# First version of a three-block graph-transformer kernel (attention, feed-forward, attention) with hand-placed semaphores

A Trainium2 kernel in raw Bass, reviewed for correctness before it was run.

## The reference

~~~python
import numpy as np
import jax
import jax.numpy as jnp
def _softmax(x, axis=-1):
    return jax.nn.softmax(x, axis=axis)
def _gelu(x):
    return jax.nn.gelu(x, approximate=True)
def _silu(x):
    return jax.nn.silu(x)
def _sigmoid(x):
    return jax.nn.sigmoid(x)
def _layernorm(x, axis=-1, eps=1e-05):
    m = jnp.mean(x, axis=axis, keepdims=True)
    v = jnp.var(x, axis=axis, keepdims=True)
    return (x - m) / jnp.sqrt(v + eps)
def _scatter_add(tgt, idx, src, axis=0):
    return tgt.at[idx].add(src)
def _segment_sum(src, seg, n):
    return jax.ops.segment_sum(src, seg, n)
kernel_name = 'mk_adj_resnorm_d2_adj_r2_83e2f4'
def setup_inputs(seed: int=0):
    np.random.seed(seed)
    _w = jnp.asarray
    def _rec_inputs():
        import jax
        import jax.numpy as jnp
        _gk = jax.random.key(seed)
        x = -0.0001538 + 1 * jax.random.normal(jax.random.fold_in(_gk, 1), (16, 512, 384), jnp.float32)
        _a = jax.random.bernoulli(jax.random.fold_in(_gk, 2), 0.0078125, (16, 512, 512))
        _a = jnp.logical_or(_a, jnp.swapaxes(_a, -1, -2))
        _a = jnp.logical_or(_a, jnp.eye(512, dtype=bool))
        _af = _a.astype(jnp.float32)
        _af = _af * jax.random.uniform(jax.random.fold_in(_gk, 3), (16, 512, 512), jnp.float32, 0.05, 5.06092)
        adj = _af
        return (x, adj)
    x, adj = _rec_inputs()
    def _L0_gnn_setup():
        import jax, jax.numpy as jnp
        import numpy as np
        D_MODEL = 384
        NHEADS = 8
        D_FF = 1536
        B, N = (8, 512)
        EPS = 1e-06
        def _rmsnorm(x, alpha, gamma):
            x = x * jax.lax.rsqrt(jnp.mean(x * x, axis=-1, keepdims=True) + EPS)
            return alpha * x + gamma
        key = jax.random.key(seed)
        ks = jax.random.split(key, 10)
        d, f = (D_MODEL, D_FF)
        s = 1.0 / np.sqrt(d)
        inp = {'x': jax.random.normal(ks[0], (B, N, d), dtype=jnp.float32), 'attn_bias': jax.random.normal(ks[1], (B, N, N), dtype=jnp.float32), 'wq': jax.random.normal(ks[2], (d, d), dtype=jnp.float32) * s, 'bq': jnp.zeros((d,), jnp.float32), 'wk': jax.random.normal(ks[3], (d, d), dtype=jnp.float32) * s, 'bk': jnp.zeros((d,), jnp.float32), 'wv': jax.random.normal(ks[4], (d, d), dtype=jnp.float32) * s, 'bv': jnp.zeros((d,), jnp.float32), 'wo': jax.random.normal(ks[5], (d, d), dtype=jnp.float32) * s, 'bo': jnp.zeros((d,), jnp.float32), 'w1': jax.random.normal(ks[6], (d, f), dtype=jnp.float32) * s, 'b1': jnp.zeros((f,), jnp.float32), 'w2': jax.random.normal(ks[7], (f, d), dtype=jnp.float32) * (1.0 / np.sqrt(f)), 'b2': jnp.zeros((d,), jnp.float32), 'alpha1': jnp.ones((d,), jnp.float32), 'gamma1': jnp.ones((d,), jnp.float32), 'alpha2': jnp.ones((d,), jnp.float32), 'gamma2': jnp.ones((d,), jnp.float32)}
        return inp
    _L0_gnn_all = _L0_gnn_setup()
    _L0_gnn_in = {k: v for k, v in _L0_gnn_all.items() if k in ('wq', 'bq', 'wk', 'bk', 'wv', 'bv', 'wo', 'bo', 'w1', 'b1', 'w2', 'b2', 'alpha1', 'gamma1', 'alpha2', 'gamma2')}
    del _L0_gnn_all
    def _L1_gnn_setup():
        import jax, jax.numpy as jnp
        import numpy as np
        NUM_HEADS = 12
        HIDDEN = 384
        HEAD = HIDDEN // NUM_HEADS
        B, N = (16, 256)
        key = jax.random.key(seed)
        ks = jax.random.split(key, 9)
        s = 0.02
        return {'x': jax.random.normal(ks[0], (B, N, HIDDEN), jnp.float32), 'spatial_encoding': jax.random.normal(ks[1], (B, N, N), jnp.float32), 'edge_encoding': jax.random.normal(ks[2], (B, N, N), jnp.float32), 'Wq': jax.random.normal(ks[3], (HIDDEN, HIDDEN), jnp.float32) * s, 'Wk': jax.random.normal(ks[4], (HIDDEN, HIDDEN), jnp.float32) * s, 'Wv': jax.random.normal(ks[5], (HIDDEN, HIDDEN), jnp.float32) * s, 'bv': jax.random.normal(ks[6], (HIDDEN,), jnp.float32) * s, 'Wo': jax.random.normal(ks[7], (HIDDEN, HIDDEN), jnp.float32) * s, 'bo': jax.random.normal(ks[8], (HIDDEN,), jnp.float32) * s}
    _L1_gnn_all = _L1_gnn_setup()
    _L1_gnn_in = {k: v for k, v in _L1_gnn_all.items() if k in ('Wq', 'Wk', 'Wv', 'bv', 'Wo', 'bo')}
    del _L1_gnn_all
    return {'x': x, 'adj': adj, 'L0_gnn_wq': _L0_gnn_in['wq'], 'L0_gnn_bq': _L0_gnn_in['bq'], 'L0_gnn_wk': _L0_gnn_in['wk'], 'L0_gnn_bk': _L0_gnn_in['bk'], 'L0_gnn_wv': _L0_gnn_in['wv'], 'L0_gnn_bv': _L0_gnn_in['bv'], 'L0_gnn_wo': _L0_gnn_in['wo'], 'L0_gnn_bo': _L0_gnn_in['bo'], 'L0_gnn_w1': _L0_gnn_in['w1'], 'L0_gnn_b1': _L0_gnn_in['b1'], 'L0_gnn_w2': _L0_gnn_in['w2'], 'L0_gnn_b2': _L0_gnn_in['b2'], 'L0_gnn_alpha1': _L0_gnn_in['alpha1'], 'L0_gnn_gamma1': _L0_gnn_in['gamma1'], 'L0_gnn_alpha2': _L0_gnn_in['alpha2'], 'L0_gnn_gamma2': _L0_gnn_in['gamma2'], 'L1_gnn_Wq': _L1_gnn_in['Wq'], 'L1_gnn_Wk': _L1_gnn_in['Wk'], 'L1_gnn_Wv': _L1_gnn_in['Wv'], 'L1_gnn_bv': _L1_gnn_in['bv'], 'L1_gnn_Wo': _L1_gnn_in['Wo'], 'L1_gnn_bo': _L1_gnn_in['bo']}
def reference(x, adj, L0_gnn_wq, L0_gnn_bq, L0_gnn_wk, L0_gnn_bk, L0_gnn_wv, L0_gnn_bv, L0_gnn_wo, L0_gnn_bo, L0_gnn_w1, L0_gnn_b1, L0_gnn_w2, L0_gnn_b2, L0_gnn_alpha1, L0_gnn_gamma1, L0_gnn_alpha2, L0_gnn_gamma2, L1_gnn_Wq, L1_gnn_Wk, L1_gnn_Wv, L1_gnn_bv, L1_gnn_Wo, L1_gnn_bo):
    import jax
    import jax.numpy as jnp
    def _L0_gnn_ref(x, attn_bias, wq, bq, wk, bk, wv, bv, wo, bo, w1, b1, w2, b2, alpha1, gamma1, alpha2, gamma2):
        import jax, jax.numpy as jnp
        import numpy as np
        D_MODEL = 384
        NHEADS = 8
        D_FF = 1536
        B, N = (8, 512)
        EPS = 1e-06
        def _rmsnorm(x, alpha, gamma):
            x = x * jax.lax.rsqrt(jnp.mean(x * x, axis=-1, keepdims=True) + EPS)
            return alpha * x + gamma
        b, n, d = x.shape
        h = NHEADS
        dh = d // h
        scaling = dh ** (-0.5)
        def split_heads(t):
            return t.reshape(b, n, h, dh).transpose(0, 2, 1, 3)
        q = split_heads(x @ wq + bq)
        k = split_heads(x @ wk + bk)
        v = split_heads(x @ wv + bv)
        scores = jnp.einsum('bhqd,bhkd->bhqk', q, k) * scaling
        scores = scores + attn_bias[:, None, :, :]
        attn = jax.nn.softmax(scores, axis=-1)
        ctx = jnp.einsum('bhij,bhjd->bhid', attn, v)
        ctx = ctx.transpose(0, 2, 1, 3).reshape(b, n, d)
        attn_out = ctx @ wo + bo
        x = _rmsnorm(x + attn_out, alpha1, gamma1)
        ff = jax.nn.silu(x @ w1 + b1) @ w2 + b2
        x = _rmsnorm(x + ff, alpha2, gamma2)
        return x
    def _L1_gnn_ref(x, spatial_encoding, edge_encoding, Wq, Wk, Wv, bv, Wo, bo):
        import jax, jax.numpy as jnp
        import numpy as np
        NUM_HEADS = 12
        HIDDEN = 384
        HEAD = HIDDEN // NUM_HEADS
        B, N = (16, 256)
        b, n, h = x.shape
        scale = jnp.asarray(HIDDEN, x.dtype) ** (-0.5)
        q = (x @ Wq.T).reshape(b, n, NUM_HEADS, HEAD)
        k = (x @ Wk.T).reshape(b, n, NUM_HEADS, HEAD)
        v = (x @ Wv.T + bv).reshape(b, n, NUM_HEADS, HEAD)
        bias = (spatial_encoding + edge_encoding)[:, None]
        scores = jnp.einsum('bqhd,bkhd->bhqk', q, k) * scale + bias
        row_nonzero = jnp.any(scores != 0, axis=-1, keepdims=True)
        scores = jnp.where(row_nonzero, scores, -jnp.inf)
        p = jax.nn.softmax(scores, axis=-1)
        p = jnp.nan_to_num(p)
        out = jnp.einsum('bhqk,bkhd->bqhd', p, v).reshape(b, n, h)
        return out @ Wo.T + bo
    x = _layernorm(x + _L0_gnn_ref(x, adj, L0_gnn_wq, L0_gnn_bq, L0_gnn_wk, L0_gnn_bk, L0_gnn_wv, L0_gnn_bv, L0_gnn_wo, L0_gnn_bo, L0_gnn_w1, L0_gnn_b1, L0_gnn_w2, L0_gnn_b2, L0_gnn_alpha1, L0_gnn_gamma1, L0_gnn_alpha2, L0_gnn_gamma2), axis=-1)
    x = _layernorm(x + _L1_gnn_ref(x, adj, adj, L1_gnn_Wq, L1_gnn_Wk, L1_gnn_Wv, L1_gnn_bv, L1_gnn_Wo, L1_gnn_bo), axis=-1)
    return x
_drawn_inputs = setup_inputs
def setup_inputs(seed=0):
    import zlib
    import numpy as np
    out = dict(_drawn_inputs(seed))
    spreads = {'L0_gnn_bq': (0.0, 0.8),
     'L0_gnn_bk': (0.0, 0.8),
     'L0_gnn_bv': (0.0, 0.1),
     'L0_gnn_bo': (0.0, 0.1),
     'L0_gnn_b1': (0.0, 0.34),
     'L0_gnn_b2': (0.0, 0.1),
     'L0_gnn_alpha1': (1.0, 0.2),
     'L0_gnn_gamma1': (1.0, 0.2),
     'L0_gnn_alpha2': (1.0, 0.2),
     'L0_gnn_gamma2': (1.0, 0.2)}
    factors = {'L1_gnn_Wq': 8.0, 'L1_gnn_Wk': 8.0, 'L1_gnn_bv': 6.312, 'L1_gnn_bo': 2.998}
    for name, (base, spread) in spreads.items():
        noise = np.random.default_rng([zlib.crc32(name.encode()), seed]).standard_normal(out[name].shape)
        drawn = base * np.exp(spread * noise) if base else spread * noise
        out[name] = jnp.asarray(drawn.astype(out[name].dtype))
    for name, factor in factors.items():
        out[name] = (out[name] * factor).astype(out[name].dtype)
    return out
~~~

## The kernel

A first version; none has passed the check yet.

The kernel runs two biased-attention layers and one SiLU feed-forward layer over 16 batches, each as its own block with one hand-written program per engine. Every fp32 matmul is split into float32r high and low halves, so that three or four products recover close to fp32 accuracy. A PSUM ring, double-buffered SBUF tiles and counting semaphores with per-trip offsets let the five engines overlap. Residuals and both norms are fused into the tail of each block.

~~~python
from contextlib import ExitStack
import concourse.bass as bass
from concourse import mybir
P = 128
ALU = mybir.AluOpType
ACT = mybir.ActivationFunctionType
F32 = mybir.dt.float32
F32R = mybir.dt.float32r
RMS_EPS = 1e-6
LN_EPS = 1e-5
class Layer:
    def __init__(self, name, heads, dim, passes, adj_factor, rms, guard):
        self.name, self.H, self.dh, self.passes = name, heads, dim, passes
        self.adj_factor, self.rms, self.guard = adj_factor, rms, guard
        D = heads * dim
        self.rows = 2 * dim if passes == 2 else 4 * dim
        self.lo_at = 64 if dim > 32 else 32
        self.per_tile = 2 if dim > 32 else 4
        self.row_step = P // self.per_tile
        self.NT = heads // self.per_tile
        self.wo_pieces = [(h // self.per_tile, (h % self.per_tile) * self.row_step, dim, h * dim) for h in range(heads)]
        self.pieces = []
        for m in range(D // P):
            at, out = m * P, []
            while at < (m + 1) * P:
                h = at // dim
                n = min((h + 1) * dim, (m + 1) * P) - at
                out.append((at - m * P, n, h, at - h * dim))
                at += n
            self.pieces.append(out)
        if passes == 2:
            self.q_to = [(0, 0, 0), (1, 0, dim)]
            self.k_to = [(0, 1, 0), (1, 1, dim), (1, 2, 0), (0, 2, dim)]
        else:
            self.q_to = [(0, 0, 0), (0, 0, dim), (1, 0, 2 * dim), (1, 0, 3 * dim)]
            self.k_to = [(0, 1, 0), (1, 1, dim), (0, 1, 2 * dim), (1, 1, 3 * dim)]
        self.stacks = 1 + len({s for _, s, _ in self.k_to})
def attention_layer(nc, L, x, adj, w, ident_d, out):
    B, N, D = x.shape
    H, dh, NT, M3, QT = L.H, L.dh, L.NT, D // P, N // P
    SCALE = (float(dh) ** -0.5) if L.rms else (float(D) ** -0.5)
    q_scale = SCALE / L.adj_factor
    HALF = QT // 2
    XT, QK, VV, SS = 0, M3, M3 + 2 * M3, M3 + 2 * M3 + QT
    OO = SS + QT * H
    R = OO + QT
    RING = 3
    def prior(n):
        if n >= RING:
            return n - RING
        return max(m for m in range(R) if m % RING == n) - R
    n_copies = [sum(len(L.pieces[m]) * len(to) for m in range(M3)) * 16 for to in (L.q_to, L.k_to)]
    def copied(to, which, m):
        return sum(len(L.pieces[k]) * len(to) for k in range(m)) * 16
    with ExitStack() as ctx:
        def sb(name, shape, dt=F32):
            return ctx.enter_context(nc.sbuf_tensor(f"{L.name}_{name}", shape, dt))
        def sem(name):
            return ctx.enter_context(nc.semaphore(f"{L.name}_{name}"))
        wq_h, wk_h, wv_h = (sb(n, [P, M3, D], F32R) for n in ("wq_h", "wk_h", "wv_h"))
        wq_l, wk_l, wv_l = (sb(n, [P, M3, D], F32R) for n in ("wq_l", "wk_l", "wv_l"))
        wo_h, wo_l = sb("wo_h", [P, NT, D], F32R), sb("wo_l", [P, NT, D], F32R)
        bq, bk = sb("bq", [P, M3]), sb("bk", [P, M3])
        bv_row, bo_row = sb("bv_row", [P, D]), sb("bo_row", [P, D])
        al_row, ga_row = (sb("al_row", [P, D]), sb("ga_row", [P, D])) if L.rms else (None, None)
        ident = sb("ident", [P, P])
        minus_half = sb("minus_half", [P, QT])
        adj_sb = sb("adj", [P, QT, N])
        x_in = sb("x_in", [P, QT, D])
        at_h, at_l = sb("at_h", [P, 4, N], F32R), sb("at_l", [P, 4, N], F32R)
        ctx_f = sb("ctx_f", [P, 4, N])
        qk_half = sb("qk_half", [P, 2, 2, N], F32R)
        stack = sb("stack", [P, L.stacks, H, N], F32R)
        v_f = sb("v_f", [P, 2, D])
        v_hl = sb("v_hl", [P, QT, H, 2 * L.lo_at], F32R)
        probs = sb("probs", [P, 2, QT, N])
        neg_s = sb("neg_s", [P, 2, N])
        neg_max, row_sum, row_abs, row_inv = (sb(n, [P, 2, QT]) for n in ("neg_max", "row_sum", "row_abs", "row_inv"))
        pt_h, pt_l = sb("pt_h", [P, QT, N], F32R), sb("pt_l", [P, QT, N], F32R)
        ctx_lo = sb("ctx_lo", [dh, N])
        y = sb("y", [P, QT, D])
        stat = sb("stat", [P, QT, 6])
        mean_var = sb("mean_var", [P, QT, 2])
        spread, rstd = sb("spread", [P, QT]), sb("rstd", [P, QT])
        ring = ctx.enter_context(nc.psum_tensor(f"{L.name}_ring", [P, RING, N], F32))
        pt_ps = ctx.enter_context(nc.psum_tensor(f"{L.name}_pt_ps", [P, 2, HALF, N], F32))
        pv_ps = ctx.enter_context(nc.psum_tensor(f"{L.name}_pv_ps", [P, N], F32))
        const_in, consts_set, w_hi, w_lo, bias_set = (sem(n) for n in ("const_in", "consts_set", "w_hi", "w_lo", "bias_set"))
        norm_begun = sem("norm_begun")
        x_loaded, adj_loaded, x_kept = sem("x_loaded"), sem("adj_loaded"), sem("x_kept")
        bank_full = sem("bank_full")
        xt_hi, xt_lo = sem("xt_hi"), sem("xt_lo")
        qk_hi, qk_lo = sem("qk_hi"), sem("qk_lo")
        q_copied, k_copied = sem("q_copied"), sem("k_copied")
        v_sum, v_hi, v_lo = sem("v_sum"), sem("v_hi"), sem("v_lo")
        s_ready, p_exp, inv_made, inv_ready, p_norm = (sem(n) for n in ("s_ready", "p_exp", "inv_made", "inv_ready", "p_norm"))
        pt_full, pt_hi, pt_lo = sem("pt_full"), sem("pt_hi"), sem("pt_lo")
        pv_full, ctx_part, ctx_done = sem("pv_full"), sem("ctx_part"), sem("ctx_done")
        ctx_hi, ctx_lo_done = sem("ctx_hi"), sem("ctx_lo_done")
        y_bias, y_res, y_stat, spread_made, rstd_ready, y_scaled, y_ready, y_stored = (
            sem(n) for n in ("y_bias", "y_res", "y_stat", "spread_made", "rstd_ready", "y_scaled", "y_ready", "y_stored"))
        block = ctx.enter_context(nc.Block())
        raw = {"wq": probs[:, 0].rearrange("p a b -> p (a b)")[:, 0:M3 * D].rearrange("p (a b) -> p a b", a=M3),
               "wk": probs[:, 1].rearrange("p a b -> p (a b)")[:, 0:M3 * D].rearrange("p (a b) -> p a b", a=M3),
               "wv": y[:, 0:M3, :],
               "wo": ctx_f[:, :, :].rearrange("p a b -> p (a b)")[:, 0:NT * D].rearrange("p (a b) -> p a b", a=NT)}
        by_head = lambda ap: ap.rearrange("p (h d) -> p h d", h=H)
        v_his = [v_hl[:, t, :, 0:dh] for t in range(QT)]
        v_los = [v_hl[:, t, :, L.lo_at:L.lo_at + dh] for t in range(QT)]
        n_const = 3 + len(L.wo_pieces) + 3 + (2 if L.rms else 0) + (2 if L.rms else 0)
        halves = [("wq", wq_h, wq_l), ("wk", wk_h, wk_l), ("wv", wv_h, wv_l), ("wo", wo_h, wo_l)]
        x_t = x.rearrange("b (t p) d -> b p t d", p=P)
        adj_t = adj.rearrange("b (t p) n -> b p t n", p=P)
        out_t = out.rearrange("b (t p) d -> b p t d", p=P)
        @block.sync
        def _(sp):
            sp.wait_ge(consts_set, 1)
            for name in ("wq", "wk", "wv"):
                sp.dma_start(raw[name], w[name].rearrange("(t p) n -> p t n", p=P)).then_inc(const_in, 16)
            for tile, row, n, r0 in L.wo_pieces:
                sp.dma_start(raw["wo"][row:row + n, tile, :], w["wo"][r0:r0 + n, :]).then_inc(const_in, 16)
            sp.dma_start(bv_row[:], w["bv"]).then_inc(const_in, 16)
            sp.dma_start(bo_row[:], w["bo"]).then_inc(const_in, 16)
            sp.dma_start(ident[:], ident_d).then_inc(const_in, 16)
            if L.rms:
                sp.dma_start(bq[:], w["bq"]).then_inc(const_in, 16)
                sp.dma_start(bk[:], w["bk"]).then_inc(const_in, 16)
                sp.dma_start(al_row[:], w["alpha"]).then_inc(const_in, 16)
                sp.dma_start(ga_row[:], w["gamma"]).then_inc(const_in, 16)
            sp.dma_start(x_in[:], x_t[0]).then_inc(x_loaded, 16)
            sp.dma_start(adj_sb[:], adj_t[0]).then_inc(adj_loaded, 16)
            sp.wait_ge(w_lo, len(halves))
            def batch(i, last):
                sp.wait_ge(x_loaded, i * 16 + 16)
                sp.wait_ge(y_stored, i * 16 + 16)
                sp.dma_start(y[:], x_in[:]).then_inc(x_kept, 16)
                for m in range(M3):
                    for which, (to, done) in enumerate(((L.q_to, q_copied), (L.k_to, k_copied))):
                        sp.wait_ge(qk_lo, i * (2 * M3) + (2 * m + which + 1))
                        for row, n, h, d in L.pieces[m]:
                            for half, s, first in to:
                                sp.dma_start(stack[first + d:first + d + n, s, h, :].bitcast(F32),
                                             qk_half[row:row + n, which, half, :].bitcast(F32)).then_inc(done, 16)
                if not last:
                    sp.wait_ge(bank_full, i * R + M3)
                    sp.wait_ge(x_kept, i * 16 + 16)
                    sp.dma_start(x_in[:], x_t[i + 1]).then_inc(x_loaded, 16)
                    sp.wait_ge(s_ready, i * (QT * H) + QT * H)
                    sp.dma_start(adj_sb[:], adj_t[i + 1]).then_inc(adj_loaded, 16)
                sp.wait_ge(y_ready, i * QT + QT)
                sp.dma_start(out_t[i], y[:]).then_inc(y_stored, 16)
            with sp.Fori(0, B - 1) as i:
                batch(i, False)
            batch(B - 1, True)
            sp.wait_ge(y_stored, B * 16 + 16)
        @block.gpsimd
        def _(pool):
            pool.memset(ctx_f[:], 0.0).then_inc(consts_set, 1)
            pool.memset(v_hl[:].bitcast(F32), 0.0).then_inc(consts_set, 1)
            pool.memset(minus_half[:], -0.5).then_inc(consts_set, 1)
            if not L.rms:
                pool.memset(bq[:], 0.0).then_inc(consts_set, 1)
                pool.memset(bk[:], 0.0).then_inc(consts_set, 1)
            pool.wait_ge(consts_set, 3 if L.rms else 5)
            with pool.Fori(0, B) as i:
                pool.wait_ge(x_kept, i * 16 + 16)
                for t in range(QT):
                    pool.tensor_tensor(out=y[:, t], in0=y[:, t], in1=bo_row[:], op=ALU.add).then_inc(y_bias, 1)
                for h in range(H):
                    pool.wait_ge(inv_ready, i * H + (h + 1))
                    pool.sem_inc(norm_begun, 1)
                    for t in range(QT):
                        pool.tensor_scalar(out=probs[:, h % 2, t], in0=probs[:, h % 2, t],
                                           scalar1=row_inv[:, h % 2, t:t + 1], scalar2=1.0,
                                           op0=ALU.mult, op1=ALU.mult).then_inc(p_norm, 1)
                pool.wait_ge(spread_made, i + 1)
                pool.tensor_tensor(out=rstd[:], in0=spread[:], in1=minus_half[:], op=ALU.pow).then_inc(rstd_ready, 1)
        def split_by_act(act):
            act.wait_ge(const_in, 16 * n_const)
            for name, hi, lo in halves:
                act.activation(hi[:], raw[name], ACT.Copy, scale=q_scale if name == "wq" else 1.0).then_inc(w_hi, 1)
        @block.scalar
        def _(act):
            split_by_act(act)
            if L.rms:
                act.activation(bq[:], bq[:], ACT.Copy, scale=q_scale).then_inc(bias_set, 1)
                act.wait_ge(bias_set, 1)
            with act.Fori(0, B) as i:
                for d in range(M3):
                    act.wait_ge(bank_full, i * R + (XT + d + 1))
                    act.activation(at_h[:, d], ring[:, (XT + d) % RING], ACT.Copy).then_inc(xt_hi, 1)
                for m in range(M3):
                    for which, (bias, to, done) in enumerate(((bq, L.q_to, q_copied), (bk, L.k_to, k_copied))):
                        n = QK + 2 * m + which
                        act.wait_ge(bank_full, i * R + (n + 1))
                        if m:
                            act.wait_ge(done, i * n_copies[which] + copied(to, which, m))
                        act.activation(qk_half[:, which, 0], ring[:, n % RING], ACT.Identity,
                                       bias=bias[:, m:m + 1]).then_inc(qk_hi, 1)
                for t in range(QT):
                    act.wait_ge(v_sum, i * QT + (t + 1))
                    act.activation(v_his[t], by_head(v_f[:, t % 2]), ACT.Copy).then_inc(v_hi, 1)
                def exps(h):
                    for t in range(QT):
                        act.wait_ge(s_ready, i * (QT * H) + (QT * h + t + 1))
                        if h >= 2 and t == 0:
                            act.wait_ge(pt_full, i * (2 * H) + 2 * (h - 1))
                        e = act.activation(probs[:, h % 2, t], neg_s[:, t % 2], ACT.Exp, scale=-1.0,
                                           bias=neg_max[:, h % 2, t:t + 1], accum_out=row_sum[:, h % 2, t:t + 1])
                        if L.guard:
                            e = act.activation(neg_s[:, t % 2], neg_s[:, t % 2], ACT.Abs,
                                               accum_out=row_abs[:, h % 2, t:t + 1])
                        e.then_inc(p_exp, 1)
                def ctx_tile(c):
                    act.wait_ge(ctx_done, i * H + (c + 1) * L.per_tile)
                    act.activation(at_h[:, c], ctx_f[:, c], ACT.Copy).then_inc(ctx_hi, 1)
                exps(0)
                for h in range(H + 1):
                    if h + 1 < H:
                        exps(h + 1)
                    if h >= 1:
                        act.wait_ge(pv_full, i * H + h)
                        act.activation(ctx_lo[:], pv_ps[L.lo_at:L.lo_at + dh], ACT.Copy).then_inc(ctx_part, 1)
                    if h < H:
                        for f in range(2):
                            act.wait_ge(pt_full, i * (2 * H) + (2 * h + f + 1))
                            act.activation(pt_h[:, HALF * f:HALF * f + HALF], pt_ps[:, f], ACT.Copy).then_inc(pt_hi, 1)
                    if h >= 2 and (h - 1) % L.per_tile == 0:
                        ctx_tile((h - 1) // L.per_tile - 1)
                ctx_tile(NT - 1)
                if L.rms:
                    for t in range(QT):
                        act.wait_ge(y_res, i * QT + (QT + t + 1))
                        act.activation(probs[:, 0, t, 0:D], y[:, t], ACT.Square,
                                       accum_out=mean_var[:, t, 1:2]).then_inc(y_stat, 1)
        @block.vector
        def _(dve):
            for k, (name, hi, lo) in enumerate(halves):
                dve.wait_ge(w_hi, k + 1)
                dve.scalar_tensor_tensor(out=lo[:], in0=raw[name], scalar=q_scale if name == "wq" else 1.0,
                                         in1=hi[:], op0=ALU.mult, op1=ALU.subtract).then_inc(w_lo, 1)
            dve.wait_ge(w_lo, 4)
            dve.sem_inc(y_res, QT)
            dve.sem_inc(y_stored, 16)
            with dve.Fori(0, B) as i:
                for d in range(M3):
                    dve.wait_ge(xt_hi, i * M3 + (d + 1))
                    dve.tensor_tensor(out=at_l[:, d], in0=ring[:, (XT + d) % RING], in1=at_h[:, d],
                                      op=ALU.subtract).then_inc(xt_lo, 1)
                for m in range(M3):
                    for which, (bias, to, done) in enumerate(((bq, L.q_to, q_copied), (bk, L.k_to, k_copied))):
                        n = QK + 2 * m + which
                        dve.wait_ge(qk_hi, i * (2 * M3) + (2 * m + which + 1))
                        dve.scalar_tensor_tensor(out=qk_half[:, which, 1], in0=ring[:, n % RING],
                                                 scalar=bias[:, m:m + 1], in1=qk_half[:, which, 0],
                                                 op0=ALU.add, op1=ALU.subtract).then_inc(qk_lo, 1)
                for t in range(QT + 1):
                    if t < QT:
                        n = VV + t
                        dve.wait_ge(bank_full, i * R + (n + 1))
                        if t >= 2:
                            dve.wait_ge(v_lo, i * QT + (t - 1))
                        dve.tensor_tensor(out=v_f[:, t % 2], in0=ring[:, n % RING, 0:D], in1=bv_row[:],
                                          op=ALU.add).then_inc(v_sum, 1)
                    if t:
                        dve.wait_ge(v_hi, i * QT + t)
                        dve.tensor_tensor(out=v_los[t - 1], in0=by_head(v_f[:, (t - 1) % 2]),
                                          in1=v_his[t - 1], op=ALU.subtract).then_inc(v_lo, 1)
                def scores(h):
                    for t in range(QT):
                        k, n = QT * h + t, SS + QT * h + t
                        dve.wait_ge(w_lo, len(halves))
                        dve.wait_ge(bank_full, i * R + (n + 1))
                        if k == 0:
                            dve.wait_ge(adj_loaded, i * 16 + 16)
                        if k >= 2:
                            dve.wait_ge(p_exp, i * (QT * H) + (k - 1))
                        dve.tensor_tensor_reduce(out=neg_s[:, k % 2], in0=ring[:, n % RING], in1=adj_sb[:, t],
                                                 scale=-L.adj_factor, scalar=3.0e38, op0=ALU.add, op1=ALU.min,
                                                 accum_out=neg_max[:, h % 2, t:t + 1]).then_inc(s_ready, 1)
                def inverses(h):
                    dve.wait_ge(p_exp, i * (QT * H) + QT * (h + 1))
                    if L.guard:
                        dve.reciprocal(row_inv[:, h % 2], row_sum[:, h % 2]).then_inc(inv_made, 1)
                        dve.wait_ge(inv_made, i * H + (h + 1))
                        dve.scalar_tensor_tensor(out=row_inv[:, h % 2], in0=row_abs[:, h % 2], scalar=0.0,
                                                 in1=row_inv[:, h % 2], op0=ALU.not_equal,
                                                 op1=ALU.mult).then_inc(inv_ready, 1)
                    else:
                        dve.reciprocal(row_inv[:, h % 2], row_sum[:, h % 2]).then_inc(inv_ready, 1)
                def ctx_tile(c):
                    dve.wait_ge(ctx_hi, i * NT + (c + 1))
                    dve.tensor_tensor(out=at_l[:, c], in0=ctx_f[:, c], in1=at_h[:, c],
                                      op=ALU.subtract).then_inc(ctx_lo_done, 1)
                scores(0)
                inverses(0)
                for h in range(H + 1):
                    if h + 1 < H:
                        scores(h + 1)
                    if h >= 1:
                        g = h - 1
                        row = (g % L.per_tile) * L.row_step
                        dve.wait_ge(ctx_part, i * H + h)
                        dve.tensor_tensor(out=ctx_f[row:row + dh, g // L.per_tile], in0=pv_ps[0:dh],
                                          in1=ctx_lo[:], op=ALU.add).then_inc(ctx_done, 1)
                    if h < H:
                        for f in range(2):
                            dve.wait_ge(pt_hi, i * (2 * H) + (2 * h + f + 1))
                            dve.tensor_tensor(out=pt_l[:, HALF * f:HALF * f + HALF], in0=pt_ps[:, f],
                                              in1=pt_h[:, HALF * f:HALF * f + HALF],
                                              op=ALU.subtract).then_inc(pt_lo, 1)
                    if h + 1 < H:
                        inverses(h + 1)
                    if h >= 2 and (h - 1) % L.per_tile == 0:
                        ctx_tile((h - 1) // L.per_tile - 1)
                ctx_tile(NT - 1)
                dve.wait_ge(y_bias, i * QT + QT)
                for t in range(QT):
                    n = OO + t
                    dve.wait_ge(bank_full, i * R + (n + 1))
                    dve.tensor_tensor(out=y[:, t], in0=ring[:, n % RING, 0:D], in1=y[:, t],
                                      op=ALU.add).then_inc(y_res, 1)
                if L.rms:
                    dve.wait_ge(y_stat, i * QT + QT)
                    dve.tensor_scalar(out=spread[:], in0=mean_var[:, :, 1], scalar1=1.0 / D, scalar2=RMS_EPS,
                                      op0=ALU.mult, op1=ALU.add).then_inc(spread_made, 1)
                    dve.wait_ge(rstd_ready, i + 1)
                    for t in range(QT):
                        dve.scalar_tensor_tensor(out=y[:, t], in0=y[:, t], scalar=rstd[:, t:t + 1], in1=al_row[:],
                                                 op0=ALU.mult, op1=ALU.mult).then_inc(y_scaled, 1)
                    for t in range(QT):
                        dve.wait_ge(y_scaled, i * QT + (t + 1))
                        dve.tensor_tensor(out=y[:, t], in0=y[:, t], in1=ga_row[:], op=ALU.add).then_inc(y_ready, 1)
                else:
                    for t in range(QT):
                        dve.wait_ge(y_res, i * QT + (QT + t + 1))
                        dve.bn_stats(stat[:, t], y[:, t]).then_inc(y_stat, 1)
                    for t in range(QT):
                        dve.wait_ge(w_lo, len(halves))
                        dve.wait_ge(y_stat, i * QT + (t + 1))
                        dve.bn_aggr(mean_var[:, t], stat[:, t]).then_inc(y_scaled, 1)
                    dve.wait_ge(y_scaled, i * QT + QT)
                    dve.tensor_scalar(out=spread[:], in0=mean_var[:, :, 1], scalar1=LN_EPS, scalar2=None,
                                      op0=ALU.add).then_inc(spread_made, 1)
                    dve.wait_ge(rstd_ready, i + 1)
                    for t in range(QT):
                        dve.tensor_scalar(out=y[:, t], in0=y[:, t], scalar1=mean_var[:, t, 0:1],
                                          scalar2=rstd[:, t:t + 1], op0=ALU.subtract, op1=ALU.mult).then_inc(y_ready, 1)
        @block.tensor
        def _(pe):
            pe.wait_ge(w_lo, 4)
            pe.wait_ge(consts_set, 3 if L.rms else 5)
            with pe.Fori(0, B) as i:
                def claim(n):
                    m = prior(n)
                    if m < 0:
                        pe.wait_ge(y_res, i * QT + (m + R - OO + 1))
                    else:
                        start, done, each = [u for u in ((XT, xt_lo, M3), (QK, qk_lo, 2 * M3), (VV, v_sum, QT),
                                                         (SS, s_ready, QT * H), (OO, y_res, QT)) if u[0] <= m][-1]
                        pe.wait_ge(done, i * each + (m - start + 1 + (QT if done is y_res else 0)))
                    return ring[:, n % RING]
                pe.wait_ge(x_loaded, i * 16 + 16)
                for d in range(M3):
                    bank = claim(XT + d)
                    for t in range(QT):
                        last = pe.transpose(bank[:, t * P:(t + 1) * P], x_in[:, t, d * P:(d + 1) * P], ident[:])
                    last.then_inc(bank_full, 1)
                for m in range(M3):
                    for which, (w_h_, w_l_) in enumerate(((wq_h, wq_l), (wk_h, wk_l))):
                        n = QK + 2 * m + which
                        bank = claim(n)
                        for d in range(M3):
                            if m == 0 and which == 0:
                                pe.wait_ge(xt_lo, i * M3 + (d + 1))
                            cols = slice(m * P, (m + 1) * P)
                            pe.matmul(bank, w_h_[:, d, cols], at_h[:, d], start=(d == 0), stop=False)
                            pe.matmul(bank, w_h_[:, d, cols], at_l[:, d], start=False, stop=False)
                            last = pe.matmul(bank, w_l_[:, d, cols], at_h[:, d], start=False, stop=(d == M3 - 1))
                        last.then_inc(bank_full, 1)
                for t in range(QT):
                    bank = claim(VV + t)[:, 0:D]
                    toks = slice(t * P, (t + 1) * P)
                    for d in range(M3):
                        pe.matmul(bank, at_h[:, d, toks], wv_h[:, d], start=(d == 0), stop=False)
                        pe.matmul(bank, at_h[:, d, toks], wv_l[:, d], start=False, stop=False)
                        last = pe.matmul(bank, at_l[:, d, toks], wv_h[:, d], start=False, stop=(d == M3 - 1))
                    last.then_inc(bank_full, 1)
                def scores(h):
                    for t in range(QT):
                        bank = claim(SS + QT * h + t)
                        for s in range(1, L.stacks):
                            last = pe.matmul(bank, stack[0:L.rows, 0, h, t * P:(t + 1) * P],
                                             stack[0:L.rows, s, h, :], start=(s == 1), stop=(s == L.stacks - 1))
                        last.then_inc(bank_full, 1)
                def weigh(h):
                    pe.wait_ge(pt_lo, i * (2 * H) + 2 * (h + 1))
                    if h:
                        pe.wait_ge(ctx_done, i * H + h)
                    for t in range(QT):
                        lhs = v_hl[:, t, h, :]
                        pe.matmul(pv_ps[0:2 * L.lo_at], lhs, pt_h[:, t], start=(t == 0), stop=False)
                        last = pe.matmul(pv_ps[0:2 * L.lo_at], lhs, pt_l[:, t], start=False, stop=(t == QT - 1))
                    last.then_inc(pv_full, 1)
                pe.wait_ge(q_copied, i * n_copies[0] + n_copies[0])
                pe.wait_ge(k_copied, i * n_copies[1] + n_copies[1])
                scores(0)
                pe.wait_ge(v_lo, i * QT + QT)
                for h in range(H + 1):
                    if h + 1 < H:
                        scores(h + 1)
                    if h >= 1:
                        weigh(h - 1)
                    if h < H:
                        pe.wait_ge(p_norm, i * (QT * H) + QT * (h + 1))
                        for f in range(2):
                            if h:
                                pe.wait_ge(pt_lo, i * (2 * H) + (2 * h + f - 1))
                            for c in range(HALF):
                                for t in range(QT):
                                    k = (HALF * f + c) * P
                                    last = pe.transpose(pt_ps[:, f, c, t * P:(t + 1) * P],
                                                        probs[:, h % 2, t, k:k + P], ident[:])
                            last.then_inc(pt_full, 1)
                pe.wait_ge(ctx_lo_done, i * NT + NT)
                for t in range(QT):
                    bank = claim(OO + t)[:, 0:D]
                    toks = slice(t * P, (t + 1) * P)
                    for c in range(NT):
                        pe.matmul(bank, at_h[:, c, toks], wo_h[:, c], start=(c == 0), stop=False)
                        pe.matmul(bank, at_h[:, c, toks], wo_l[:, c], start=False, stop=False)
                        last = pe.matmul(bank, at_l[:, c, toks], wo_h[:, c], start=False, stop=(c == NT - 1))
                    last.then_inc(bank_full, 1)
def feed_forward_layer(nc, a, x, w, ident_d, out):
    B, N, D = a.shape
    FT = w["w1"].shape[1] // P
    M3, QT = D // P, N // P
    RING = 4
    LAG = 2
    R = M3 + FT
    with ExitStack() as ctx:
        def sb(name, shape, dt=F32):
            return ctx.enter_context(nc.sbuf_tensor(f"ff_{name}", shape, dt))
        def sem(name):
            return ctx.enter_context(nc.semaphore(f"ff_{name}"))
        w1_raw, w2_raw = sb("w1_raw", [P, M3, FT * P]), sb("w2_raw", [P, FT, D])
        w1_h, w1_l = sb("w1_h", [P, M3, FT * P], F32R), sb("w1_l", [P, M3, FT * P], F32R)
        w2_h, w2_l = sb("w2_h", [P, FT, D], F32R), sb("w2_l", [P, FT, D], F32R)
        b1, b1_half = sb("b1", [P, FT]), sb("b1_half", [P, FT])
        b2_row, al_row, ga_row = (sb(n, [P, D]) for n in ("b2_row", "al_row", "ga_row"))
        ident, minus_half = sb("ident", [P, P]), sb("minus_half", [P, QT])
        a_in, a_res, x_res, y = (sb(n, [P, QT, D]) for n in ("a_in", "a_res", "x_res", "y"))
        at_h, at_l = sb("at_h", [P, M3, N], F32R), sb("at_l", [P, M3, N], F32R)
        tanh, lin, act_f = (sb(n, [P, 2, N]) for n in ("tanh", "lin", "act_f"))
        hid_h, hid_l = sb("hid_h", [P, 3, N], F32R), sb("hid_l", [P, 3, N], F32R)
        junk = sb("junk", [P, QT, D])
        stat, mean_var = sb("stat", [P, QT, 6]), sb("mean_var", [P, QT, 2])
        squares, spread, rstd = sb("squares", [P, QT]), sb("spread", [P, 2, QT]), sb("rstd", [P, 2, QT])
        ring = ctx.enter_context(nc.psum_tensor("ff_ring", [P, RING, N], F32))
        sums = ctx.enter_context(nc.psum_tensor("ff_sums", [P, QT, N], F32))
        const_in, consts_set, w_hi, w_lo = (sem(n) for n in ("const_in", "consts_set", "w_hi", "w_lo"))
        a_loaded, a_kept, x_loaded, x_gamma = (sem(n) for n in ("a_loaded", "a_kept", "x_loaded", "x_gamma"))
        bank_full, xt_hi, xt_lo, h_lin, h_mul, h_hi, h_lo = (
            sem(n) for n in ("bank_full", "xt_hi", "xt_lo", "h_lin", "h_mul", "h_hi", "h_lo"))
        down_done, sums_full = sem("down_done"), sem("sums_full")
        y_sum, y_res, y_square, y_scaled, y_mixed, y_stat, y_aggr, spread_made, rstd_ready, y_ready, y_stored = (
            sem(n) for n in ("y_sum", "y_res", "y_square", "y_scaled", "y_mixed", "y_stat", "y_aggr",
                             "spread_made", "rstd_ready", "y_ready", "y_stored"))
        block = ctx.enter_context(nc.Block())
        a_t, x_t, out_t = (v.rearrange("b (t p) d -> b p t d", p=P) for v in (a, x, out))
        @block.sync
        def _(sp):
            sp.dma_start(w1_raw[:], w["w1"].rearrange("(t p) n -> p t n", p=P)).then_inc(const_in, 16)
            sp.dma_start(w2_raw[:], w["w2"].rearrange("(t p) n -> p t n", p=P)).then_inc(const_in, 16)
            for to, what in ((b1, "b1"), (b2_row, "b2"), (al_row, "alpha"), (ga_row, "gamma")):
                sp.dma_start(to[:], w[what]).then_inc(const_in, 16)
            sp.dma_start(ident[:], ident_d).then_inc(const_in, 16)
            sp.dma_start(a_in[:], a_t[0]).then_inc(a_loaded, 16)
            def batch(i, last):
                sp.wait_ge(a_loaded, i * 16 + 16)
                sp.wait_ge(y_res, i * QT + QT)
                sp.dma_start(a_res[:], a_in[:]).then_inc(a_kept, 16)
                sp.wait_ge(y_mixed, i * QT + QT)
                sp.dma_start(x_res[:], x_t[i]).then_inc(x_loaded, 16)
                if not last:
                    sp.wait_ge(bank_full, i * R + M3)
                    sp.wait_ge(a_kept, i * 16 + 16)
                    sp.dma_start(a_in[:], a_t[i + 1]).then_inc(a_loaded, 16)
                sp.wait_ge(y_ready, i * QT + QT)
                sp.dma_start(out_t[i], y[:]).then_inc(y_stored, 16)
            with sp.Fori(0, B - 1) as i:
                batch(i, False)
            batch(B - 1, True)
            sp.wait_ge(y_stored, B * 16 + 16)
        @block.gpsimd
        def _(pool):
            pool.memset(minus_half[:], -0.5).then_inc(consts_set, 1)
            pool.wait_ge(consts_set, 1)
            pool.wait_ge(const_in, 16 * 7)
            with pool.Fori(0, B) as i:
                pool.wait_ge(x_loaded, i * 16 + 16)
                for t in range(QT):
                    pool.tensor_tensor(out=x_res[:, t], in0=x_res[:, t], in1=ga_row[:], op=ALU.add).then_inc(x_gamma, 1)
                for k in range(2):
                    pool.wait_ge(spread_made, i * 2 + (k + 1))
                    pool.tensor_tensor(out=rstd[:, k], in0=spread[:, k], in1=minus_half[:],
                                       op=ALU.pow).then_inc(rstd_ready, 1)
        @block.scalar
        def _(act):
            act.wait_ge(const_in, 16 * 7)
            act.activation(w1_h[:], w1_raw[:], ACT.Copy).then_inc(w_hi, 1)
            act.activation(w2_h[:], w2_raw[:], ACT.Copy, scale=0.5).then_inc(w_hi, 1)
            act.activation(b1_half[:], b1[:], ACT.Copy, scale=0.5).then_inc(w_hi, 1)
            act.wait_ge(w_hi, 3)
            with act.Fori(0, B) as i:
                for d in range(M3):
                    act.wait_ge(bank_full, i * R + (d + 1))
                    act.activation(at_h[:, d], ring[:, d % RING], ACT.Copy).then_inc(xt_hi, 1)
                for f in range(FT + 1):
                    if f < FT:
                        n = M3 + f
                        act.wait_ge(bank_full, i * R + (n + 1))
                        act.activation(tanh[:, f % 2], ring[:, n % RING], ACT.Tanh, scale=0.5, bias=b1_half[:, f:f + 1])
                        act.activation(lin[:, f % 2], ring[:, n % RING], ACT.Identity,
                                       bias=b1[:, f:f + 1]).then_inc(h_lin, 1)
                    if f:
                        g = f - 1
                        act.wait_ge(h_mul, i * FT + (g + 1))
                        if g >= 3:
                            act.wait_ge(down_done, i * FT + (g - 2))
                        act.activation(hid_h[:, g % 3], act_f[:, g % 2], ACT.Copy).then_inc(h_hi, 1)
                for t in range(QT):
                    act.wait_ge(y_res, i * QT + (QT + t + 1))
                    act.activation(junk[:, t], y[:, t], ACT.Square, accum_out=squares[:, t:t + 1]).then_inc(y_square, 1)
        @block.vector
        def _(dve):
            dve.wait_ge(w_hi, 1)
            dve.tensor_tensor(out=w1_l[:], in0=w1_raw[:], in1=w1_h[:], op=ALU.subtract).then_inc(w_lo, 1)
            dve.wait_ge(w_hi, 2)
            dve.scalar_tensor_tensor(out=w2_l[:], in0=w2_raw[:], scalar=0.5, in1=w2_h[:],
                                     op0=ALU.mult, op1=ALU.subtract).then_inc(w_lo, 1)
            dve.sem_inc(y_sum, QT)
            dve.sem_inc(y_res, QT)
            dve.sem_inc(y_mixed, QT)
            dve.sem_inc(y_stored, 16)
            with dve.Fori(0, B) as i:
                for d in range(M3):
                    dve.wait_ge(xt_hi, i * M3 + (d + 1))
                    dve.tensor_tensor(out=at_l[:, d], in0=ring[:, d % RING], in1=at_h[:, d],
                                      op=ALU.subtract).then_inc(xt_lo, 1)
                for f in range(FT + 1):
                    if f < FT:
                        dve.wait_ge(h_lin, i * FT + (f + 1))
                        if f >= 2:
                            dve.wait_ge(h_lo, i * FT + (f - 1))
                        dve.scalar_tensor_tensor(out=act_f[:, f % 2], in0=tanh[:, f % 2], scalar=1.0, in1=lin[:, f % 2],
                                                 op0=ALU.add, op1=ALU.mult).then_inc(h_mul, 1)
                    if f:
                        g = f - 1
                        dve.wait_ge(h_hi, i * FT + (g + 1))
                        dve.tensor_tensor(out=hid_l[:, g % 3], in0=act_f[:, g % 2], in1=hid_h[:, g % 3],
                                          op=ALU.subtract).then_inc(h_lo, 1)
                dve.wait_ge(y_stored, i * 16 + 16)
                for t in range(QT):
                    dve.wait_ge(sums_full, i * QT + (t + 1))
                    dve.tensor_tensor(out=y[:, t], in0=sums[:, t, 0:D], in1=b2_row[:], op=ALU.add).then_inc(y_sum, 1)
                dve.wait_ge(a_kept, i * 16 + 16)
                for t in range(QT):
                    dve.wait_ge(y_sum, i * QT + (QT + t + 1))
                    dve.tensor_tensor(out=y[:, t], in0=y[:, t], in1=a_res[:, t], op=ALU.add).then_inc(y_res, 1)
                dve.wait_ge(y_square, i * QT + QT)
                dve.tensor_scalar(out=spread[:, 0], in0=squares[:], scalar1=1.0 / D, scalar2=RMS_EPS,
                                  op0=ALU.mult, op1=ALU.add).then_inc(spread_made, 1)
                dve.wait_ge(rstd_ready, i * 2 + 1)
                for t in range(QT):
                    dve.scalar_tensor_tensor(out=y[:, t], in0=y[:, t], scalar=rstd[:, 0, t:t + 1], in1=al_row[:],
                                             op0=ALU.mult, op1=ALU.mult).then_inc(y_scaled, 1)
                dve.wait_ge(x_gamma, i * QT + QT)
                for t in range(QT):
                    dve.wait_ge(y_scaled, i * QT + (t + 1))
                    dve.tensor_tensor(out=y[:, t], in0=y[:, t], in1=x_res[:, t], op=ALU.add).then_inc(y_mixed, 1)
                for t in range(QT):
                    dve.wait_ge(y_mixed, i * QT + (QT + t + 1))
                    dve.bn_stats(stat[:, t], y[:, t]).then_inc(y_stat, 1)
                for t in range(QT):
                    dve.wait_ge(w_lo, 2)
                    dve.wait_ge(y_stat, i * QT + (t + 1))
                    dve.bn_aggr(mean_var[:, t], stat[:, t]).then_inc(y_aggr, 1)
                dve.wait_ge(y_aggr, i * QT + QT)
                dve.tensor_scalar(out=spread[:, 1], in0=mean_var[:, :, 1], scalar1=LN_EPS, scalar2=None,
                                  op0=ALU.add).then_inc(spread_made, 1)
                dve.wait_ge(rstd_ready, i * 2 + 2)
                for t in range(QT):
                    dve.tensor_scalar(out=y[:, t], in0=y[:, t], scalar1=mean_var[:, t, 0:1],
                                      scalar2=rstd[:, 1, t:t + 1], op0=ALU.subtract, op1=ALU.mult).then_inc(y_ready, 1)
        @block.tensor
        def _(pe):
            pe.wait_ge(w_lo, 2)
            pe.wait_ge(const_in, 16 * 7)
            with pe.Fori(0, B) as i:
                pe.wait_ge(a_loaded, i * 16 + 16)
                for d in range(M3):
                    for t in range(QT):
                        last = pe.transpose(ring[:, d, t * P:(t + 1) * P], a_in[:, t, d * P:(d + 1) * P], ident[:])
                    last.then_inc(bank_full, 1)
                def up(f):
                    n = M3 + f
                    if n < RING + M3 and n >= RING:
                        pe.wait_ge(xt_lo, i * M3 + (n - RING + 1))
                    elif n >= RING:
                        pe.wait_ge(h_lin, i * FT + (n - RING - M3 + 1))
                    bank, cols = ring[:, n % RING], slice(f * P, (f + 1) * P)
                    for d in range(M3):
                        if f == 0:
                            pe.wait_ge(xt_lo, i * M3 + (d + 1))
                        pe.matmul(bank, w1_h[:, d, cols], at_h[:, d], start=(d == 0), stop=False)
                        pe.matmul(bank, w1_h[:, d, cols], at_l[:, d], start=False, stop=False)
                        last = pe.matmul(bank, w1_l[:, d, cols], at_h[:, d], start=False, stop=(d == M3 - 1))
                    last.then_inc(bank_full, 1)
                def down(f):
                    pe.wait_ge(h_lo, i * FT + (f + 1))
                    for t in range(QT):
                        if f == 0:
                            pe.wait_ge(y_sum, i * QT + (t + 1))
                        toks = slice(t * P, (t + 1) * P)
                        pe.matmul(sums[:, t, 0:D], hid_h[:, f % 3, toks], w2_h[:, f], start=(f == 0), stop=False)
                        pe.matmul(sums[:, t, 0:D], hid_h[:, f % 3, toks], w2_l[:, f], start=False, stop=False)
                        last = pe.matmul(sums[:, t, 0:D], hid_l[:, f % 3, toks], w2_h[:, f],
                                         start=False, stop=(f == FT - 1))
                        if f == FT - 1:
                            last.then_inc(sums_full, 1)
                    if f < FT - 1:
                        last.then_inc(down_done, 1)
                for f in range(FT + LAG):
                    if f < FT:
                        up(f)
                    if f >= LAG:
                        down(f - LAG)
def build(nc, a, out, B, N, D):
    x1 = nc.dram_tensor("attended_dram", (B, N, D), F32, kind="Internal").ap()
    x2 = nc.dram_tensor("layer_0_dram", (B, N, D), F32, kind="Internal").ap()
    attention_layer(nc, Layer("a0", 8, 48, 2, 1.0, True, False), a["x"], a["adj"],
                    {k: a[f"L0_gnn_{n}"] for k, n in (("wq", "wq"), ("wk", "wk"), ("wv", "wv"), ("wo", "wo"), ("bq", "bq"),
                                                      ("bk", "bk"), ("bv", "bv"), ("bo", "bo"), ("alpha", "alpha1"),
                                                      ("gamma", "gamma1"))}, a["ident"], x1)
    feed_forward_layer(nc, x1, a["x"], {k: a[f"L0_gnn_{n}"] for k, n in (("w1", "w1"), ("w2", "w2"), ("b1", "b1"),
                                                                         ("b2", "b2"), ("alpha", "alpha2"),
                                                                         ("gamma", "gamma2"))}, a["ident"], x2)
    attention_layer(nc, Layer("a1", 12, 32, 1, 2.0, False, True), x2, a["adj"],
                    {k: a[f"L1_gnn_{n}"] for k, n in (("wq", "Wq"), ("wk", "Wk"), ("wv", "Wv"), ("wo", "Wo"),
                                                      ("bv", "bv"), ("bo", "bo"))}, a["ident"], out)
COLUMNS = ("L0_gnn_bq", "L0_gnn_bk", "L0_gnn_b1")
ROWS = ("L0_gnn_bv", "L0_gnn_bo", "L0_gnn_b2", "L0_gnn_alpha1", "L0_gnn_gamma1", "L0_gnn_alpha2",
        "L0_gnn_gamma2", "L1_gnn_bv", "L1_gnn_bo")
TRANSPOSED = ("L1_gnn_Wq", "L1_gnn_Wk", "L1_gnn_Wv", "L1_gnn_Wo")
def kernel(**inputs):
    import numpy as _np
    import concourse.bacc as _bacc
    from concourse import mybir as _mybir
    from concourse.bass_utils import run_bass_kernel_spmd as _run
    nc = _bacc.Bacc("TRN2", target_bir_lowering=False, num_devices=1)
    inputs = dict(inputs, ident=_np.eye(P, dtype=_np.float32))
    arrays, args = {}, {}
    for name, v in inputs.items():
        v = _np.asarray(v)
        if name in COLUMNS:
            v = v.reshape(-1, P).T
        elif name in ROWS:
            v = _np.broadcast_to(v, (P, v.shape[0]))
        elif name in TRANSPOSED:
            v = v.T
        v = _np.ascontiguousarray(v)
        arrays[f"in_{name}_dram"] = v
        args[name] = nc.dram_tensor(f"in_{name}_dram", v.shape, _mybir.dt.from_np(v.dtype), kind="ExternalInput").ap()
    B, N, D = inputs["x"].shape
    out = nc.dram_tensor("out_0_dram", (B, N, D), _mybir.dt.float32, kind="ExternalOutput").ap()
    build(nc, args, out, B, N, D)
    r = _run(nc, [arrays], core_ids=[0])
    return r.results[0]["out_0_dram"]
~~~

## The check

The check is the build for the chip, then a run in the instruction-level simulator with its race detector on. The run must end, and the outputs must be finite and agree with the reference within bounds. The ways it can end:

A. it passes
B. a data race: two accesses to the same memory (SBUF, PSUM or DRAM) that nothing orders, a PSUM bank conflict among them
C. a semaphore race: a wait that different increments can meet, or an increment or clear that is not ordered with a wait and can change what the wait sees
D. deadlock or hang: instructions wait on each other for ever, whether the build finds the cycle, the simulator stops, or the run times out
E. NaN or inf turns up in an output or on the way
F. wrong values: finite, but they differ from the reference by more than the check allows
G. a read of memory that was never written or still holds another tile's data, or an access out of bounds
H. the build refuses the kernel: no space, an operand or instruction that the hardware rules do not allow, or a check of the builder such as low-precision accumulation
I. the chip stops the program with an error

## The review, before the run

**Space.** The first attention layer uses about 207.7 KB per partition, against the 208 KiB that the Trainium skill's "SBUF — State Buffer" page calls usable. PSUM is 3+4+1 banks in attention and 4+4 in feed-forward. Both fit, the first tightly.

**Attention ring.** `bank_full` rises R times per trip (49, then 65). `prior(n)` finds the last user of a bank when R is not a multiple of 3. The wrapped claim waits `y_res` at `i * QT + k`, which matches the initial `dve.sem_inc(y_res, QT)`. Every other claim waits on the bank's last reader. Safe.

**PSUM sharing.** ACT and DVE both read `ring`, `pt_ps` and `pv_ps`, but DVE always waits on `xt_hi`, `qk_hi`, `pt_hi` or `ctx_part` first. PE rewrites `pt_ps` after `pt_lo` and `pv_ps` after `ctx_done`. No bank conflict found.

**Stack copies.** `q_copied` and `k_copied` are waited on at intermediate totals. The next group's DMAs are issued only after `qk_lo`, which itself depends on that wait, so later DMAs cannot fill the count.

**Attention buffers.**
- `probs`, `row_sum` and `row_inv` are reused two heads later, behind `pt_full` at `2 * (h - 1)`.
- `neg_s` is reused behind `p_exp` at `k - 1`.
- `pt_h` is reused behind `pv_full`.
- `y` is reused behind `y_stored`.
- The padding rows of `ctx_f` and the gaps of `v_hl` are zeroed and never dirtied.

**Same-engine reads after writes.** These go through `bias_set`, `inv_made`, `y_scaled`, `y_sum` and similar semaphores. Fine.

**Numerics.** The hi/lo stacks give all four products. Halving the scores and scaling by `-L.adj_factor` reproduces the doubled adjacency. SiLU as `(tanh + 1) * lin` with `w2` halved is right. `3.0e38` is a safe seed for the minimum.

**Feed-forward ring.** R = 15. Banks 0 to 2 are rewritten at the next trip without a claim. This is safe because PE has already passed `down(11)`, which needs `h_lo`, and so all ACT reads are done. `y_sum`, `y_res` and `y_mixed` each start at QT and gain QT per trip, matching their waits.

**Feed-forward `hid_h` slots.** This place deserves the least trust. PE increments under `if f < FT - 1: last.then_inc(down_done, 1)`. With FT = 1536/128 = 12, that is 11 increments per trip, because the last `down` signals `sums_full` instead. ACT waits with `act.wait_ge(down_done, i * FT + (g - 2))`, which assumes 12 per trip.

At trip i, ACT therefore needs `12i + g - 2 - 11i = i + g - 2` increments from the current trip, where g - 2 would be right:
- Trip 0 is exact: g = 3 needs `down(0)`.
- Trip 1, g = 3 needs `down(0)` and `down(1)`. This is stricter but can be met.
- Trip 2, g = 3 needs `down(0)` to `down(2)`, all from hidden tiles already written. At g = 11 it needs 11, exactly what the trip provides.
- Trip 3, g = 3 needs 37 in total. Earlier trips gave 33, so `down(0)` to `down(3)` must all finish.

`down(3)` waits `h_lo` at 40. That waits on DVE's fourth subtraction of the trip, which waits `h_hi` at 40. That increment comes from the very `hid_h[:, 3 % 3]` copy ACT is holding back. ACT, DVE and PE form a cycle. SP then sits on `y_ready` and Pool on `spread_made`. B is 16, so trip 3 is reached.

No other increment of `down_done` exists. The error only makes waits stricter, so trips 1 and 2 show no race or wrong value before the stop.

**Remaining doubts before that point.** `stack` is filled through `bitcast(F32)` and then read as float32r, which a builder check on rounding could refuse. `y_stored` takes both a DVE `sem_inc` of 16 and DMA increments; in attention these are ordered because SP waits for the first 16.

Chances: A 2%, B 3%, C 2%, D 84%, E 1%, F 2%, G 1%, H 4%, I 1%.

Forecast: D.

## The result

The version deadlocked.

~~~text
DeadlockException: Deadlock detected!
simulate(): machine quiescent with 43 timeline(s) still parked — deadlock:
  core 0 I-1954: parked on SemWait { wait: SyncWait { sync_type: semaphore, id: 166, ant_name: Some("ff_y_ready"), wait_mode: sem_ge_reg, wait_value: None, wait_reg: Some("SP_tmp_1930") }, receive_overhead_ns: 0 }
  core 0 I-1989: parked on SemWait { wait: SyncWait { sync_type: semaphore, id: 164, ant_name: Some("ff_spread_made"), wait_mode: sem_ge_reg, wait_value: None, wait_reg: Some("Pool_tmp_1986") }, receive_overhead_ns: 35 }
  core 0 I-1991: parked on DeviceAcquire { device: Engine { engine: Pool, component: WAIT_STAGE }, role: OTHER, parts: DeviceParts { mask: 65535, mode: 0 } }
  core 0 I-2065: parked on SemWait { wait: SyncWait { sync_type: semaphore, id: 155, ant_name: Some("ff_down_done"), wait_mode: sem_ge_reg, wait_value: None, wait_reg: Some("Activation_tmp_2034") }, receive_overhead_ns: 8 }
  core 0 I-2067: parked on DeviceAcquire { device: Engine { engine: Activation, component: WAIT_STAGE }, role: OTHER, parts: DeviceParts { mask: 65535, mode: 0 } }
  core 0 I-2222: parked on SemWait { wait: SyncWait { sync_type: semaphore, id: 153, ant_name: Some("ff_h_hi"), wait_mode: sem_ge_reg, wait_value: None, wait_reg: Some("DVE_tmp_2209") }, receive_overhead_ns: 7 }
  core 0 I-2224: parked on DeviceAcquire { device: Engine { engine: DVE, component: WAIT_STAGE }, role: OTHER, parts: DeviceParts { mask: 65535, mode: 0 } }
  core 0 I-2525: parked on DeviceAcquire { device: Engine { engine: PE, component: WAIT_STAGE }, role: OTHER, parts: DeviceParts { mask: 65535, mode: 0 } }
  core 0 I-2525: parked on SemWait { wait: SyncWait { sync_type: semaphore, id: 154, ant_name: Some("ff_h_lo"), wait_mode: sem_ge_reg, wait_value: None, wait_reg: Some("PE_tmp_2522") }, receive_overhead_ns: 29 }
  core 0 I-2526: parked on DeviceAcquire { device: Engine { engine: PE, component: WAIT_STAGE }, role: OTHER, parts: DeviceParts { mask: 65535, mode: 0 } }
  core 0 I-2527: parked on DeviceAcquire { device: Engine { engine: PE, component: WAIT_STAGE }, role: OTHER, parts: DeviceParts { mask: 65535, mode: 0 } }
  core 0 I-2528: parked on DeviceAcquire { device: Engine { engine: PE, component: WAIT_STAGE }, role: OTHER, parts: DeviceParts { mask: 65535, mode: 0 } }
  core 0 I-2529: parked on DeviceAcquire { device: Engine { engine: PE, component: WAIT_STAGE }, role: OTHER, parts: DeviceParts { mask: 65535, mode: 0 } }
  core 0 I-2530: parked on DeviceAcquire { device: Engine { engine: PE, component: WAIT_STAGE }, role: OTHER, parts: DeviceParts { mask: 65535, mode: 0 } }
[cut]
~~~

## The repair

A later version passed the same check. Against the failing version:

~~~diff
--- before.py
+++ after.py
@@ -86,7 +86,7 @@
         pt_ps = ctx.enter_context(nc.psum_tensor(f"{L.name}_pt_ps", [P, 2, HALF, N], F32))
         pv_ps = ctx.enter_context(nc.psum_tensor(f"{L.name}_pv_ps", [P, N], F32))
         const_in, consts_set, w_hi, w_lo, bias_set = (sem(n) for n in ("const_in", "consts_set", "w_hi", "w_lo", "bias_set"))
-        norm_begun = sem("norm_begun")
+        norm_begun, sum_begun = sem("norm_begun"), sem("sum_begun")
         x_loaded, adj_loaded, x_kept = sem("x_loaded"), sem("adj_loaded"), sem("x_kept")
         bank_full = sem("bank_full")
         xt_hi, xt_lo = sem("xt_hi"), sem("xt_lo")
@@ -269,12 +269,12 @@
                 def scores(h):
                     for t in range(QT):
                         k, n = QT * h + t, SS + QT * h + t
-                        dve.wait_ge(w_lo, len(halves))
                         dve.wait_ge(bank_full, i * R + (n + 1))
                         if k == 0:
                             dve.wait_ge(adj_loaded, i * 16 + 16)
                         if k >= 2:
                             dve.wait_ge(p_exp, i * (QT * H) + (k - 1))
+                        dve.sem_inc(sum_begun, 1)
                         dve.tensor_tensor_reduce(out=neg_s[:, k % 2], in0=ring[:, n % RING], in1=adj_sb[:, t],
                                                  scale=-L.adj_factor, scalar=3.0e38, op0=ALU.add, op1=ALU.min,
                                                  accum_out=neg_max[:, h % 2, t:t + 1]).then_inc(s_ready, 1)
@@ -527,7 +527,7 @@
                         g = f - 1
                         act.wait_ge(h_mul, i * FT + (g + 1))
                         if g >= 3:
-                            act.wait_ge(down_done, i * FT + (g - 2))
+                            act.wait_ge(down_done, i * (FT - 1) + (g - 2))
                         act.activation(hid_h[:, g % 3], act_f[:, g % 2], ACT.Copy).then_inc(h_hi, 1)
                 for t in range(QT):
                     act.wait_ge(y_res, i * QT + (QT + t + 1))
~~~

## Which parts matter

Each of these was run through the same check:

- only the part of the repair at lines 89 to 89 (from `norm_begun = sem("norm_begun")`) of the failing version: deadlocked, as before
- only the part of the repair at lines 272 to 272 (from `dve.wait_ge(w_lo, len(halves))`) of the failing version: deadlocked, as before
- only the part of the repair at lines 530 to 530 (from `act.wait_ge(down_done, i * FT + (g - 2))`) of the failing version: passed the check

## Why

**The fault.** The feed-forward block counts freed hidden-tile slots with `down_done`. PE raises it only under `if f < FT - 1:`, because the last `down` raises `sums_full` instead. With `FT = 12`, one trip of the batch loop gives 11 increments.

ACT waits with `act.wait_ge(down_done, i * FT + (g - 2))`, an offset of 12 per trip. Each completed trip leaves the wait one increment further ahead of the count.

**The arithmetic.** Slot `g % 3` was last read by `down(g - 3)`, so the right demand is `g - 2` increments of the current trip. In trip `i`, counted from 0, the line demands `12i + g - 2 - 11i = i + g - 2`.

- Trip 0 demands `g - 2`, which is exact.
- Trip 1 demands `g - 1`, so `down(g - 2)` must finish. It reads a tile already written.
- Trip 2 demands `g`, so `down(g - 1)` must finish. It also reads a tile already written. The largest demand, at `g = 11`, is 11, which the trip can supply.
- Trip 3 at `g = 3` demands 37 in all. Earlier trips gave 33, so four are needed from this one: `down(0)` to `down(3)`.

**Code order in trip 3.**
- On ACT, the wait at `g = 3` stands before the copy into `hid_h[:, g % 3]`, which raises `h_hi` to 40.
- On DVE, `dve.wait_ge(h_hi, i * FT + (g + 1))`, here 40, stands before the subtraction that raises `h_lo` to 40.
- On PE, `pe.wait_ge(h_lo, i * FT + (f + 1))`, here 40, stands at the head of `down(3)`, before the increment ACT needs.

ACT therefore waits for PE, PE for DVE, and DVE for ACT's own copy. `up(5)`, which PE runs just before `down(3)`, does not stop it: its `h_lin` wait asks for the second tile of the trip, already done.

**The message.** The tool shows these waits: Activation on `ff_down_done`, DVE on `ff_h_hi`, PE on `ff_h_lo`. SP on `ff_y_ready` and Pool on `ff_spread_made` wait for the tail of the same trip and are victims. Most of the `WAIT_STAGE` entries shown carry later instruction ids on the same engines and are queued behind these; one carries the id of PE's own waiting instruction, I-2525.

**The repair.** Line 530 becomes `i * (FT - 1) + (g - 2)`. The offset now equals the 11 increments per trip, so every trip asks for `down(0)` to `down(g - 3)`. This part alone passed the check.

It is a cure, since the wait still covers the last reader of the slot. Slots 0 to 2 of the next trip need no such wait: ACT ends a trip behind `y_res`, which follows `sums_full` from the last `down`.

**What has nothing to do with it.** Line 89, which declares `sum_begun`, deadlocked alone. So did line 272, the removed `w_lo` wait in the attention scores; DVE had already passed `dve.wait_ge(w_lo, 4)` there. The added `dve.sem_inc(sum_begun, 1)` is not listed as a part of its own, but the check does not need it, since line 530 passed without it.

**Not settled.** The register values are not printed and the listing is cut, so trip 3 and the value 37 come from the count above, not from the tool.

## On a chip

The same waits and increments would run on a chip, so the engines would be expected to stop in the same cycle and the execute to end in a timeout. This rests on the code and on the Trainium skill's "Debugging Trainium Hangs" page, which lists unsatisfiable semaphore waits among the usual causes of a hang; no chip run is shown.

## The review in hindsight

The review forecast D and named the cause. The deciding step was to count `down_done` under `if f < FT - 1` as 11 per trip and set that against the `i * FT` offset. It then carried the shortfall forward trip by trip until the demand reached a tile not yet written, "Trip 3, g = 3 needs 37 in total". The five semaphores it named for the stall (`down_done`, `h_hi`, `h_lo`, `y_ready`, `spread_made`) are the ones the tool printed.

Its remaining doubts, the `bitcast(F32)` copies into `stack` and the two sources of `y_stored`, are closed, as far as this check goes, by the run in which line 530 alone passed with both unchanged.

One small flaw changed nothing. The space note sets 207.7 KB against 208 KiB and calls the fit tight. The tiles of the first attention layer add up to 207,688 bytes, about 202.8 KiB, so the two units were mixed and roughly 5 KiB were free.

## What to carry to other kernels

For a counting semaphore waited on as `i * each + k`, count the increments that one trip of the loop body really makes, without any iteration that an `if` leaves out, and compare that number with `each`. A shortfall of one can run correctly for several trips while slack absorbs it, so work out the trip at which the growing demand reaches an instruction that lies behind the wait itself. Look hardest where the last iteration signals a different semaphore from the others.
